# Denser packing of the diagonal field groups, a shared bf16 split of the bilinear matrices through a DRAM scratch, and a shorter start of the first block

A Trainium2 kernel in raw Bass, reviewed for correctness before it was run.

## The reference

~~~python
import numpy as np
import jax
import jax.numpy as jnp
def _softmax(x, axis=-1):
    return jax.nn.softmax(x, axis=axis)
def _gelu(x):
    return jax.nn.gelu(x, approximate=True)
def _silu(x):
    return jax.nn.silu(x)
def _sigmoid(x):
    return jax.nn.sigmoid(x)
def _layernorm(x, axis=-1, eps=1e-05):
    m = jnp.mean(x, axis=axis, keepdims=True)
    v = jnp.var(x, axis=axis, keepdims=True)
    return (x - m) / jnp.sqrt(v + eps)
def _scatter_add(tgt, idx, src, axis=0):
    return tgt.at[idx].add(src)
def _segment_sum(src, seg, n):
    return jax.ops.segment_sum(src, seg, n)
kernel_name = 'mk_dlrm_tower_d1_rec_r8_ef890d'
def setup_inputs(seed: int=0):
    np.random.seed(seed)
    _w = jnp.asarray
    def _rec_inputs():
        import jax
        import jax.numpy as jnp
        _tk = jax.random.key(seed)
        dense_ctx = jax.random.normal(jax.random.fold_in(_tk, 190), (2048, 16), jnp.float32)
        ids = jnp.stack([jax.random.randint(jax.random.fold_in(_tk, 200 + f), (2048,), 0, v, jnp.int32) for f, v in enumerate([12500, 12500, 12500, 125000, 1250, 1250, 125000, 12500, 1250, 1250, 125000, 1250, 1250, 1000, 12500, 1000, 1000, 125000, 1000, 12500, 1000, 1000, 12500, 1000, 12500, 1000, 1250, 125000, 12500, 12500, 1000, 12500, 12500, 1000, 12500, 125000, 1000, 1250, 1250, 12500])], axis=1)
        tbl_0 = 0.05 * jax.random.normal(jax.random.fold_in(_tk, 500 + 0), (12500, 32), jnp.float32)
        tbl_1 = 0.05 * jax.random.normal(jax.random.fold_in(_tk, 500 + 1), (12500, 32), jnp.float32)
        tbl_2 = 0.05 * jax.random.normal(jax.random.fold_in(_tk, 500 + 2), (12500, 32), jnp.float32)
        tbl_3 = 0.05 * jax.random.normal(jax.random.fold_in(_tk, 500 + 3), (125000, 32), jnp.float32)
        tbl_4 = 0.05 * jax.random.normal(jax.random.fold_in(_tk, 500 + 4), (1250, 32), jnp.float32)
        tbl_5 = 0.05 * jax.random.normal(jax.random.fold_in(_tk, 500 + 5), (1250, 32), jnp.float32)
        tbl_6 = 0.05 * jax.random.normal(jax.random.fold_in(_tk, 500 + 6), (125000, 32), jnp.float32)
        tbl_7 = 0.05 * jax.random.normal(jax.random.fold_in(_tk, 500 + 7), (12500, 32), jnp.float32)
        tbl_8 = 0.05 * jax.random.normal(jax.random.fold_in(_tk, 500 + 8), (1250, 32), jnp.float32)
        tbl_9 = 0.05 * jax.random.normal(jax.random.fold_in(_tk, 500 + 9), (1250, 32), jnp.float32)
        tbl_10 = 0.05 * jax.random.normal(jax.random.fold_in(_tk, 500 + 10), (125000, 32), jnp.float32)
        tbl_11 = 0.05 * jax.random.normal(jax.random.fold_in(_tk, 500 + 11), (1250, 32), jnp.float32)
        tbl_12 = 0.05 * jax.random.normal(jax.random.fold_in(_tk, 500 + 12), (1250, 32), jnp.float32)
        tbl_13 = 0.05 * jax.random.normal(jax.random.fold_in(_tk, 500 + 13), (1000, 32), jnp.float32)
        tbl_14 = 0.05 * jax.random.normal(jax.random.fold_in(_tk, 500 + 14), (12500, 32), jnp.float32)
        tbl_15 = 0.05 * jax.random.normal(jax.random.fold_in(_tk, 500 + 15), (1000, 32), jnp.float32)
        tbl_16 = 0.05 * jax.random.normal(jax.random.fold_in(_tk, 500 + 16), (1000, 32), jnp.float32)
        tbl_17 = 0.05 * jax.random.normal(jax.random.fold_in(_tk, 500 + 17), (125000, 32), jnp.float32)
        tbl_18 = 0.05 * jax.random.normal(jax.random.fold_in(_tk, 500 + 18), (1000, 32), jnp.float32)
        tbl_19 = 0.05 * jax.random.normal(jax.random.fold_in(_tk, 500 + 19), (12500, 32), jnp.float32)
        tbl_20 = 0.05 * jax.random.normal(jax.random.fold_in(_tk, 500 + 20), (1000, 32), jnp.float32)
        tbl_21 = 0.05 * jax.random.normal(jax.random.fold_in(_tk, 500 + 21), (1000, 32), jnp.float32)
        tbl_22 = 0.05 * jax.random.normal(jax.random.fold_in(_tk, 500 + 22), (12500, 32), jnp.float32)
        tbl_23 = 0.05 * jax.random.normal(jax.random.fold_in(_tk, 500 + 23), (1000, 32), jnp.float32)
        tbl_24 = 0.05 * jax.random.normal(jax.random.fold_in(_tk, 500 + 24), (12500, 32), jnp.float32)
        tbl_25 = 0.05 * jax.random.normal(jax.random.fold_in(_tk, 500 + 25), (1000, 32), jnp.float32)
        tbl_26 = 0.05 * jax.random.normal(jax.random.fold_in(_tk, 500 + 26), (1250, 32), jnp.float32)
        tbl_27 = 0.05 * jax.random.normal(jax.random.fold_in(_tk, 500 + 27), (125000, 32), jnp.float32)
        tbl_28 = 0.05 * jax.random.normal(jax.random.fold_in(_tk, 500 + 28), (12500, 32), jnp.float32)
        tbl_29 = 0.05 * jax.random.normal(jax.random.fold_in(_tk, 500 + 29), (12500, 32), jnp.float32)
        tbl_30 = 0.05 * jax.random.normal(jax.random.fold_in(_tk, 500 + 30), (1000, 32), jnp.float32)
        tbl_31 = 0.05 * jax.random.normal(jax.random.fold_in(_tk, 500 + 31), (12500, 32), jnp.float32)
        tbl_32 = 0.05 * jax.random.normal(jax.random.fold_in(_tk, 500 + 32), (12500, 32), jnp.float32)
        tbl_33 = 0.05 * jax.random.normal(jax.random.fold_in(_tk, 500 + 33), (1000, 32), jnp.float32)
        tbl_34 = 0.05 * jax.random.normal(jax.random.fold_in(_tk, 500 + 34), (12500, 32), jnp.float32)
        tbl_35 = 0.05 * jax.random.normal(jax.random.fold_in(_tk, 500 + 35), (125000, 32), jnp.float32)
        tbl_36 = 0.05 * jax.random.normal(jax.random.fold_in(_tk, 500 + 36), (1000, 32), jnp.float32)
        tbl_37 = 0.05 * jax.random.normal(jax.random.fold_in(_tk, 500 + 37), (1250, 32), jnp.float32)
        tbl_38 = 0.05 * jax.random.normal(jax.random.fold_in(_tk, 500 + 38), (1250, 32), jnp.float32)
        tbl_39 = 0.05 * jax.random.normal(jax.random.fold_in(_tk, 500 + 39), (12500, 32), jnp.float32)
        _rk = jax.random.fold_in(_tk, 7)
        W_top1 = 0.0354441 * jax.random.normal(jax.random.fold_in(_tk, 801), (796, 512), jnp.float32)
        W_top2 = 0.0441942 * jax.random.normal(jax.random.fold_in(_tk, 802), (512, 256), jnp.float32)
        W_top3 = 0.0625 * jax.random.normal(jax.random.fold_in(_tk, 803), (256, 1), jnp.float32)
        b_top1 = jnp.zeros((512,), jnp.float32)
        b_top2 = jnp.zeros((256,), jnp.float32)
        return (dense_ctx, ids, tbl_0, tbl_1, tbl_2, tbl_3, tbl_4, tbl_5, tbl_6, tbl_7, tbl_8, tbl_9, tbl_10, tbl_11, tbl_12, tbl_13, tbl_14, tbl_15, tbl_16, tbl_17, tbl_18, tbl_19, tbl_20, tbl_21, tbl_22, tbl_23, tbl_24, tbl_25, tbl_26, tbl_27, tbl_28, tbl_29, tbl_30, tbl_31, tbl_32, tbl_33, tbl_34, tbl_35, tbl_36, tbl_37, tbl_38, tbl_39, W_top1, b_top1, W_top2, b_top2, W_top3)
    dense_ctx, ids, tbl_0, tbl_1, tbl_2, tbl_3, tbl_4, tbl_5, tbl_6, tbl_7, tbl_8, tbl_9, tbl_10, tbl_11, tbl_12, tbl_13, tbl_14, tbl_15, tbl_16, tbl_17, tbl_18, tbl_19, tbl_20, tbl_21, tbl_22, tbl_23, tbl_24, tbl_25, tbl_26, tbl_27, tbl_28, tbl_29, tbl_30, tbl_31, tbl_32, tbl_33, tbl_34, tbl_35, tbl_36, tbl_37, tbl_38, tbl_39, W_top1, b_top1, W_top2, b_top2, W_top3 = _rec_inputs()
    def _L0_rec_setup():
        import jax, jax.numpy as jnp
        import numpy as np
        NUM_FIELDS = 40
        EMBED_DIM = 32
        BATCH = 512
        NUM_PAIRS = NUM_FIELDS * (NUM_FIELDS - 1) // 2
        key = jax.random.key(seed)
        k1, k2 = jax.random.split(key)
        inputs = jax.random.normal(k1, (BATCH, NUM_FIELDS, EMBED_DIM), dtype=jnp.float32)
        std = (2.0 / (EMBED_DIM + EMBED_DIM)) ** 0.5
        bilinear_matrices = jax.random.normal(k2, (NUM_PAIRS, EMBED_DIM, EMBED_DIM), dtype=jnp.float32) * std
        return {'inputs': inputs, 'bilinear_matrices': bilinear_matrices}
    _L0_rec_all = _L0_rec_setup()
    _L0_rec_in = {k: v for k, v in _L0_rec_all.items() if k in ('bilinear_matrices',)}
    del _L0_rec_all
    return {'dense_ctx': dense_ctx, 'ids': ids, 'tbl_0': tbl_0, 'tbl_1': tbl_1, 'tbl_2': tbl_2, 'tbl_3': tbl_3, 'tbl_4': tbl_4, 'tbl_5': tbl_5, 'tbl_6': tbl_6, 'tbl_7': tbl_7, 'tbl_8': tbl_8, 'tbl_9': tbl_9, 'tbl_10': tbl_10, 'tbl_11': tbl_11, 'tbl_12': tbl_12, 'tbl_13': tbl_13, 'tbl_14': tbl_14, 'tbl_15': tbl_15, 'tbl_16': tbl_16, 'tbl_17': tbl_17, 'tbl_18': tbl_18, 'tbl_19': tbl_19, 'tbl_20': tbl_20, 'tbl_21': tbl_21, 'tbl_22': tbl_22, 'tbl_23': tbl_23, 'tbl_24': tbl_24, 'tbl_25': tbl_25, 'tbl_26': tbl_26, 'tbl_27': tbl_27, 'tbl_28': tbl_28, 'tbl_29': tbl_29, 'tbl_30': tbl_30, 'tbl_31': tbl_31, 'tbl_32': tbl_32, 'tbl_33': tbl_33, 'tbl_34': tbl_34, 'tbl_35': tbl_35, 'tbl_36': tbl_36, 'tbl_37': tbl_37, 'tbl_38': tbl_38, 'tbl_39': tbl_39, 'W_top1': W_top1, 'b_top1': b_top1, 'W_top2': W_top2, 'b_top2': b_top2, 'W_top3': W_top3, 'L0_rec_bilinear_matrices': _L0_rec_in['bilinear_matrices']}
def reference(dense_ctx, ids, tbl_0, tbl_1, tbl_2, tbl_3, tbl_4, tbl_5, tbl_6, tbl_7, tbl_8, tbl_9, tbl_10, tbl_11, tbl_12, tbl_13, tbl_14, tbl_15, tbl_16, tbl_17, tbl_18, tbl_19, tbl_20, tbl_21, tbl_22, tbl_23, tbl_24, tbl_25, tbl_26, tbl_27, tbl_28, tbl_29, tbl_30, tbl_31, tbl_32, tbl_33, tbl_34, tbl_35, tbl_36, tbl_37, tbl_38, tbl_39, W_top1, b_top1, W_top2, b_top2, W_top3, L0_rec_bilinear_matrices):
    import jax
    import jax.numpy as jnp
    def _L0_rec_ref(inputs, bilinear_matrices):
        import jax, jax.numpy as jnp
        import numpy as np
        NUM_FIELDS = 40
        EMBED_DIM = 32
        BATCH = 512
        NUM_PAIRS = NUM_FIELDS * (NUM_FIELDS - 1) // 2
        num_fields = inputs.shape[1]
        iidx, jidx = jnp.triu_indices(num_fields, k=1)
        xi = inputs[:, iidx, :]
        xj = inputs[:, jidx, :]
        out = jnp.einsum('bpd,pde,bpe->bp', xi, bilinear_matrices, xj)
        return out
    e = jnp.stack([tbl_0[ids[:, 0]], tbl_1[ids[:, 1]], tbl_2[ids[:, 2]], tbl_3[ids[:, 3]], tbl_4[ids[:, 4]], tbl_5[ids[:, 5]], tbl_6[ids[:, 6]], tbl_7[ids[:, 7]], tbl_8[ids[:, 8]], tbl_9[ids[:, 9]], tbl_10[ids[:, 10]], tbl_11[ids[:, 11]], tbl_12[ids[:, 12]], tbl_13[ids[:, 13]], tbl_14[ids[:, 14]], tbl_15[ids[:, 15]], tbl_16[ids[:, 16]], tbl_17[ids[:, 17]], tbl_18[ids[:, 18]], tbl_19[ids[:, 19]], tbl_20[ids[:, 20]], tbl_21[ids[:, 21]], tbl_22[ids[:, 22]], tbl_23[ids[:, 23]], tbl_24[ids[:, 24]], tbl_25[ids[:, 25]], tbl_26[ids[:, 26]], tbl_27[ids[:, 27]], tbl_28[ids[:, 28]], tbl_29[ids[:, 29]], tbl_30[ids[:, 30]], tbl_31[ids[:, 31]], tbl_32[ids[:, 32]], tbl_33[ids[:, 33]], tbl_34[ids[:, 34]], tbl_35[ids[:, 35]], tbl_36[ids[:, 36]], tbl_37[ids[:, 37]], tbl_38[ids[:, 38]], tbl_39[ids[:, 39]]], axis=1)
    z = _L0_rec_ref(e, L0_rec_bilinear_matrices)
    z = z.reshape(z.shape[0], -1)
    h = jnp.concatenate([z, dense_ctx], axis=1)
    h = jnp.maximum(h @ W_top1 + b_top1, 0.0)
    h = jnp.maximum(h @ W_top2 + b_top2, 0.0)
    y = h @ W_top3
    return y
_drawn_inputs = setup_inputs
def setup_inputs(seed=0):
    import zlib
    import numpy as np
    out = dict(_drawn_inputs(seed))
    spreads = {'b_top1': (0.0, 0.1), 'b_top2': (0.0, 0.1)}
    factors = {'tbl_0': 3.61,
     'tbl_1': 3.386,
     'tbl_2': 3.526,
     'tbl_3': 2.959,
     'tbl_4': 3.321,
     'tbl_5': 3.053,
     'tbl_6': 3.507,
     'tbl_7': 3.286,
     'tbl_8': 3.058,
     'tbl_9': 2.919,
     'tbl_10': 3.248,
     'tbl_11': 3.709,
     'tbl_12': 2.937,
     'tbl_13': 3.263,
     'tbl_14': 3.271,
     'tbl_15': 3.343,
     'tbl_16': 3.243,
     'tbl_17': 3.098,
     'tbl_18': 3.487,
     'tbl_19': 3.305,
     'tbl_20': 3.114,
     'tbl_21': 3.394,
     'tbl_22': 3.265,
     'tbl_23': 2.93,
     'tbl_24': 3.34,
     'tbl_25': 3.438,
     'tbl_26': 3.048,
     'tbl_27': 3.448,
     'tbl_28': 3.141,
     'tbl_29': 3.269,
     'tbl_30': 3.333,
     'tbl_31': 2.957,
     'tbl_32': 3.35,
     'tbl_33': 3.215,
     'tbl_34': 3.229,
     'tbl_35': 3.202,
     'tbl_36': 3.547,
     'tbl_37': 3.339,
     'tbl_38': 3.284,
     'tbl_39': 3.098}
    for name, (base, spread) in spreads.items():
        noise = np.random.default_rng([zlib.crc32(name.encode()), seed]).standard_normal(out[name].shape)
        drawn = base * np.exp(spread * noise) if base else spread * noise
        out[name] = jnp.asarray(drawn.astype(out[name].dtype))
    for name, factor in factors.items():
        out[name] = (out[name] * factor).astype(out[name].dtype)
    return out
~~~

## The kernel before

This version passed the check below.

~~~python
from contextlib import ExitStack
import concourse.bass as bass
from concourse import mybir
F32, BF16, I32 = mybir.dt.float32, mybir.dt.bfloat16, mybir.dt.int32
ALU, ACT = mybir.AluOpType, mybir.ActivationFunctionType
P = 128
BATCH, FIELDS, D, DENSE = 2048, 40, 32, 16
HID1, HID2 = 512, 256
BLK = 256
NB = BATCH // BLK
BT = BLK // P
GF = P // D
NG = FIELDS // GF
DMA = 16
def plan():
    units = []
    for G in range(NG):
        for a in range(G):
            units.append((G, [GF * a + k for k in range(GF)]))
        units.append((G, [GF * G + k for k in range(GF - 1)]))
    G, fields = units[0]
    if len(units) % 2:
        units[0:1] = [(G, fields[:2]), (G, fields[2:])]
    return units
UNITS = plan()
NU = len(UNITS)
FIRST_CHUNK = [sum(len(f) for _, f in UNITS[:u]) for u in range(NU + 1)]
CHUNKS = FIRST_CHUNK[NU]
LAST_UNIT_OF = [max(u for u in range(NU) if UNITS[u][0] == G) for G in range(NG)]
FIRST_UNIT_OF = [min(u for u in range(NU) if UNITS[u][0] == G) for G in range(NG)]
LAST_USE_OF = [max(u for u in range(NU) if UNITS[u][1][0] // GF == g) for g in range(NG)]
SPAN = 8
ZCH = 4 * SPAN
ZT = -(-CHUNKS // ZCH)
H1T, H2T = HID1 // P, HID2 // P
HJ = H1T + H2T + 1
PIECE = 8
NP = -(-CHUNKS // PIECE)
RING = 5
LAPS = NG // RING
AHEAD = 4
TURN_AT = {g: FIRST_UNIT_OF[NG - 1] + 1 + 2 * g for g in range(AHEAD)}
TURN_AT |= {4: 3, 5: 7, 6: 12, 7: 18, 8: 25, 9: 33}
TURN_FIRST = {g: FIRST_UNIT_OF[g] - 2 for g in range(AHEAD, NG)}
PRE = 3
MLP_AT = [2, 3, 4, 5, 6, 7, 8]
def place(c):
    tile, r = divmod(c, ZCH)
    q, o = r % 4, r // 4
    return tile, q, o, o == 0, (o == SPAN - 1 or c + 4 >= CHUNKS)
def turns_in(first, last):
    out = {}
    for g in range(AHEAD, NG):
        out[(TURN_FIRST if first else TURN_AT)[g]] = (g, 0)
    if not last:
        for g in range(AHEAD):
            out[TURN_AT[g]] = (g, 1)
    return out
def tower(nc, ids, dense, tables, m_rows, w1, b1, w2, b2, w3, out):
    ctx = ExitStack()
    with ctx:
        def sb(name, shape, dt):
            return ctx.enter_context(nc.sbuf_tensor(name, shape, dt))
        def sem(name):
            return ctx.enter_context(nc.semaphore(name))
        ident = sb("ident", [P, P], F32)
        identb = sb("identb", [P, P], BF16)
        sel = sb("sel", [P, GF * (SPAN - 1) + 32], F32)
        pass1 = sb("pass1", [P, CHUNKS, P], BF16)
        pass2 = sb("pass2", [P, CHUNKS, P], BF16)
        m_in = sb("m_in", [P, 2, PIECE * P], F32)
        w1_sb = sb("w1_sb", [P, ZT, HID1], F32)
        w2_sb = sb("w2_sb", [P, H1T, HID2], F32)
        w3_sb = sb("w3_sb", [P, H2T], F32)
        b1_sb = sb("b1_sb", [P, H1T], F32)
        b2_sb = sb("b2_sb", [P, H2T], F32)
        idx_first = sb("idx_first", [P, BT, FIELDS], I32)
        idx = sb("idx", [P, LAPS, BT, FIELDS // LAPS], I32)
        rows = sb("rows", [P, RING, BT, P], F32)
        rest = sb("rest", [P, 2, BT, P], F32)
        parts = sb("parts", [P, 2, BT * GF, 4, D], BF16)
        xparts = sb("xparts", [P, FIELDS, BLK], BF16)
        xcols = sb("xcols", [P, NG, BLK], F32)
        prod = sb("prod", [P, 2, GF, BLK], F32)
        dpad = sb("dpad", [P, BT, 32], F32)
        z = sb("z", [P, ZT, BLK], F32)
        h1 = sb("h1", [P, H1T, BLK], F32)
        h2 = sb("h2", [P, H2T, BLK], F32)
        y = sb("y", [1, BLK], F32)
        Y = [ctx.enter_context(nc.psum_tensor(f"Y{k}", [P, GF, BLK], F32)) for k in range(2)]
        Z = [ctx.enter_context(nc.psum_tensor(f"Z{k}", [P, 512], F32)) for k in range(2)]
        turn = ctx.enter_context(nc.psum_tensor("turn", [P, 512], F32))
        H = ctx.enter_context(nc.psum_tensor("H", [P, 512], F32))
        turnb = turn[:, :].bitcast(BF16)
        s_zero = sem("s_zero")
        s_const = sem("s_const")
        s_idx_first = sem("s_idx_first")
        s_idx = [sem(f"s_idx{k}") for k in range(LAPS)]
        s_begun = sem("s_begun")
        s_rows = [sem(f"s_rows{k}") for k in range(RING)]
        s_hi = sem("s_hi")
        s_rest = sem("s_rest")
        s_mid = sem("s_mid")
        s_parts = sem("s_parts")
        s_turned = sem("s_turned")
        s_cols = sem("s_cols")
        s_y = sem("s_y")
        s_prod = sem("s_prod")
        s_z = sem("s_z")
        s_zs = sem("s_zs")
        s_h = sem("s_h")
        s_hs = sem("s_hs")
        s_min = [sem(f"s_min{k}") for k in range(2)]
        s_mh = sem("s_mh")
        s_mr = sem("s_mr")
        s_mm = sem("s_mm")
        s_m = sem("s_m")
        s_w = sem("s_w")
        s_dense = sem("s_dense")
        s_out = sem("s_out")
        block = ctx.enter_context(nc.Block())
        def some(value):
            return not isinstance(value, int) or value > 0
        def rows_by(n, g):
            return (n * LAPS + g // RING + 1) * GF * BT * DMA
        def pieces_by(u):
            return -(-FIRST_CHUNK[min(u, NU - 1) + 1] // PIECE)
        def piece(p):
            lo, hi = PIECE * p, min(PIECE * (p + 1), CHUNKS)
            return (pass1[:, lo:hi, :].rearrange("p c n -> p (c n)"), pass2[:, lo:hi, :].rearrange("p c n -> p (c n)"),
                    m_in[:, p % 2, 0:(hi - lo) * P])
        def pieces_at(u):
            done = pieces_by(AHEAD_PIECES + u - 1) if u >= 0 else 0
            return range(done, pieces_by(AHEAD_PIECES + u))
        AHEAD_PIECES = 4
        @block.sync
        def _(sp):
            def load_idx(n, lap):
                if not isinstance(n, int):
                    for k in range(RING):
                        sp.wait_ge(s_rows[k], rows_by(n - 1, lap * RING + k))
                w = FIELDS // LAPS
                src = ids.rearrange("(n t p) f -> p n t f", t=BT, p=P)
                if isinstance(n, int):
                    src = src[:, n, :, lap * w:(lap + 1) * w]
                else:
                    src = src[:, bass.ds(n, 1), :, lap * w:(lap + 1) * w].rearrange("p n t f -> p (n t) f")
                sp.dma_start(idx[:, lap, :, :], src).then_inc(s_idx[lap], DMA)
            def load_dense(n):
                if some(n * ZT):
                    sp.wait_ge(s_z, n * ZT)
                src = dense.rearrange("(n t p) f -> p n t f", t=BT, p=P)
                if isinstance(n, int):
                    src = src[:, n, :, :]
                else:
                    src = src[:, bass.ds(n, 1), :, :].rearrange("p n t f -> p (n t) f")
                sp.dma_start(dpad[:, :, 32 - DENSE:32], src).then_inc(s_dense, DMA)
            def store(n):
                sp.wait_ge(s_hs, (n + 1) * HJ)
                dst = out.rearrange("(n b) o -> n (b o)", b=BLK)
                if isinstance(n, int):
                    dst = dst[n:n + 1, :]
                else:
                    dst = dst[bass.ds(n, 1), :]
                sp.dma_start(dst, y[:, :]).then_inc(s_out, DMA)
            sp.dma_start(idx_first[:, :, :], ids[0:BLK, :].rearrange("(t p) f -> p t f", p=P)).then_inc(s_idx_first, DMA)
            for lap in range(LAPS):
                load_idx(1, lap)
            sp.wait_ge(s_const, 1)
            for p in range(NP):
                if p >= 2:
                    sp.wait_ge(s_m, p - 1)
                lo, hi = PIECE * P * p, min(PIECE * (p + 1), CHUNKS) * P
                for q in range(4):
                    sp.dma_start(m_in[D * q:D * (q + 1), p % 2, 0:hi - lo], m_rows[:, lo:hi])\
                      .then_inc(s_min[p % 2], DMA)
                if p == 2:
                    load_dense(0)
                if p == 8:
                    sp.dma_start(w1_sb[:, :, :], w1.rearrange("(t p) n -> p t n", p=P)).then_inc(s_w, DMA)
                    sp.dma_start(w2_sb[:, :, :], w2.rearrange("(t p) n -> p t n", p=P)).then_inc(s_w, DMA)
                    sp.dma_start(w3_sb[:, :], w3).then_inc(s_w, DMA)
                    sp.dma_start(b1_sb[:, :], b1).then_inc(s_w, DMA)
                    sp.dma_start(b2_sb[:, :], b2).then_inc(s_w, DMA)
            load_dense(1)
            with sp.Fori(0, NB - 2) as n:
                load_idx(n + 2, 0)
                store(n)
                load_idx(n + 2, 1)
                load_dense(n + 2)
            store(NB - 2)
            store(NB - 1)
            sp.wait_ge(s_out, NB * DMA)
        @block.gpsimd
        def _(pool):
            pool.memset(ident[:, :], 0.0).then_inc(s_zero, 1)
            pool.memset(identb[:, :], 0.0).then_inc(s_zero, 1)
            pool.memset(sel[:, :], 0.0).then_inc(s_zero, 1)
            pool.memset(dpad[:, :, 0:32 - DENSE], 0.0).then_inc(s_zero, 1)
            pool.wait_ge(s_zero, 4)
            for m in (ident, identb):
                pool.affine_select(out=m[:, :], in_=m[:, :], compare_op=ALU.not_equal, fill=1.0, base=0,
                                   pattern=[[-1, P]], channel_multiplier=1).then_inc(s_zero, 1)
            for s in range(GF):
                c = GF * (SPAN - 1) + s
                pool.wait_ge(s_zero, 6 + s)
                pool.memset(sel[D * s:D * (s + 1), c:c + 1], 1.0).then_inc(s_zero, 1)
            pool.wait_ge(s_zero, 6 + GF)
            pool.engine_nop().then_inc(s_const, 1)
            def gather(n):
                for lap in range(LAPS):
                    if isinstance(n, int):
                        pool.wait_ge(s_idx_first, DMA)
                    else:
                        pool.wait_ge(s_idx[lap], n * DMA)
                    for k in range(RING):
                        g = lap * RING + k
                        if some(2 * (n * NG + g - RING + 1)):
                            pool.wait_ge(s_turned, 2 * (n * NG + g - RING + 1))
                        pool.sem_inc(s_begun, 1)
                        for f in range(GF):
                            for t in range(BT):
                                at = GF * g + f if isinstance(n, int) else GF * k + f
                                which = idx_first[:, t, at:at + 1] if isinstance(n, int) else idx[:, lap, t, at:at + 1]
                                pool.indirect_dma_start(
                                    out=rows[:, k, t, D * f:D * (f + 1)], out_offset=None,
                                    in_=tables[GF * g + f],
                                    in_offset=bass.IndirectOffsetOnAxis(ap=which, axis=0),
                                ).then_inc(s_rows[k], DMA)
            gather(0)
            with pool.Fori(1, NB) as n:
                gather(n)
        @block.tensor
        def _(pe):
            def multiply(n, u, first):
                G, fields = UNITS[u]
                if some(n * NU + u - 1):
                    pe.wait_ge(s_prod, n * NU + u - 1)
                pe.wait_ge(s_cols, 2 * (n * NG + fields[0] // GF) + 1)
                if first:
                    pe.wait_ge(s_m, pieces_by(u))
                for k, i in enumerate(fields):
                    c = FIRST_CHUNK[u] + k
                    pe.matmul(Y[u % 2][:, k, :], pass1[:, c, :], xparts[:, i, :], start=True, stop=False)
                    last = pe.matmul(Y[u % 2][:, k, :], pass2[0:96, c, :], xparts[0:96, i, :],
                                     start=False, stop=True)
                last.then_inc(s_y, 1)
            def add_up(n, u):
                pe.wait_ge(s_prod, n * NU + u + 1)
                for k in range(len(UNITS[u][1])):
                    c = FIRST_CHUNK[u] + k
                    tile, q, o, start, stop = place(c)
                    final = tile == ZT - 1
                    bank = H if final else Z[tile % 2]
                    if c == ZCH * tile:
                        if final:
                            if some(n * HJ):
                                pe.wait_ge(s_hs, n * HJ)
                        elif tile < 2:
                            if some(n * ZT - ZT + tile + 5):
                                pe.wait_ge(s_zs, n * ZT - ZT + tile + 5)
                        else:
                            pe.wait_ge(s_zs, n * ZT + tile - 1)
                    last = pe.matmul(bank[32 * q:32 * q + 32, 0:BLK],
                                     sel[:, GF * (SPAN - 1 - o):GF * (SPAN - 1 - o) + 32],
                                     prod[:, u % 2, k, :], start=start, stop=stop)
                    if c % ZCH == ZCH - 1 or c == CHUNKS - 1:
                        last.then_inc(s_z, 1)
                    if final and q == 3 and start:
                        pe.wait_ge(s_dense, (n + 1) * DMA)
                        for t in range(BT):
                            pe.matmul(H[96:P, t * P:(t + 1) * P], dpad[:, t, :], ident[:, :],
                                      start=False, stop=False, skip_group_check=True)
            def turn_parts(n, g):
                gg = n * NG + g
                if some(2 * gg):
                    pe.wait_ge(s_cols, 2 * gg)
                pe.wait_ge(s_parts, gg + 1)
                for f in range(GF):
                    for t in range(BT):
                        last = pe.transpose(turnb[:, f * BLK + t * P:f * BLK + (t + 1) * P],
                                            parts[:, g % 2, t * GF + f, :, :].rearrange("p a d -> p (a d)"),
                                            identb[:, :])
                last.then_inc(s_turned, 1)
            def turn_rows(n, g):
                pe.wait_ge(s_cols, 2 * (n * NG + g) + 1)
                for t in range(BT):
                    last = pe.transpose(turn[:, t * P:(t + 1) * P], rows[:, g % RING, t, :], ident[:, :])
                last.then_inc(s_turned, 1)
            def mlp(n, j):
                if j == 0:
                    pe.wait_ge(s_zs, (n + 1) * ZT)
                else:
                    pe.wait_ge(s_hs, n * HJ + j)
                if j < H1T:
                    steps = [(w1_sb[:, k, j * P:(j + 1) * P], z[:, k, :]) for k in range(ZT)]
                elif j < H1T + H2T:
                    m = j - H1T
                    steps = [(w2_sb[:, k, m * P:(m + 1) * P], h1[:, k, :]) for k in range(H1T)]
                else:
                    steps = [(w3_sb[:, k:k + 1], h2[:, k, :]) for k in range(H2T)]
                for k, (w, x) in enumerate(steps):
                    last = pe.matmul(H[0:w.shape[1], 0:BLK], w, x, start=k == 0, stop=k == len(steps) - 1)
                last.then_inc(s_h, 1)
            def one_block(n, first, last):
                turns = turns_in(first, last)
                for u in range(NU):
                    multiply(n, u, first)
                    if u:
                        add_up(n, u - 1)
                    elif not first:
                        add_up(n - 1, NU - 1)
                    if u in turns:
                        g, ahead = turns[u]
                        turn_parts(n + ahead, g)
                    if u - 1 in turns:
                        g, ahead = turns[u - 1]
                        turn_rows(n + ahead, g)
                    if u in MLP_AT and not first:
                        mlp(n - 1, MLP_AT.index(u))
            pe.wait_ge(s_const, 1)
            for g in range(AHEAD):
                turn_parts(0, g)
                turn_rows(0, g)
            one_block(0, True, False)
            pe.wait_ge(s_w, 5 * DMA)
            with pe.Fori(1, NB - 1) as n:
                one_block(n, False, False)
            one_block(NB - 1, False, True)
            add_up(NB - 1, NU - 1)
            for j in range(HJ):
                mlp(NB - 1, j)
        @block.scalar
        def _(act):
            def high(n, g):
                gg = n * NG + g
                act.wait_ge(s_rows[g % RING], rows_by(n, g))
                if some(2 * gg - 3):
                    act.wait_ge(s_turned, 2 * gg - 3)
                src = rows[:, g % RING, :, :].rearrange("p t (f d) -> p (t f) d", d=D)
                for a in (0, 3):
                    last = act.activation(parts[:, g % 2, :, a, :], src, ACT.Copy)
                last.then_inc(s_hi, 1)
            def middle(n, g):
                act.wait_ge(s_rest, n * NG + g + 1)
                act.activation(parts[:, g % 2, :, 1, :],
                               rest[:, g % 2, :, :].rearrange("p t (f d) -> p (t f) d", d=D),
                               ACT.Copy).then_inc(s_mid, 1)
            def save_parts(n, g):
                act.wait_ge(s_turned, 2 * (n * NG + g) + 1)
                if some(n * NU - NU + LAST_USE_OF[g] + 1):
                    act.wait_ge(s_y, n * NU - NU + LAST_USE_OF[g] + 1)
                act.activation(xparts[:, GF * g:GF * (g + 1), :].rearrange("p f b -> p (f b)"),
                               turnb[:, :], ACT.Copy).then_inc(s_cols, 1)
            def save_rows(n, g):
                act.wait_ge(s_turned, 2 * (n * NG + g) + 2)
                if some(n * NU - NU + LAST_UNIT_OF[g] + 1):
                    act.wait_ge(s_prod, n * NU - NU + LAST_UNIT_OF[g] + 1)
                act.activation(xcols[:, g, :], turn[:, 0:BLK], ACT.Copy).then_inc(s_cols, 1)
            def save_z(n, tile):
                act.wait_ge(s_z, n * ZT + tile + 1)
                if tile < ZT - 1:
                    if some(n * HJ - HJ + H1T):
                        act.wait_ge(s_h, n * HJ - HJ + H1T)
                bank = H if tile == ZT - 1 else Z[tile % 2]
                act.activation(z[:, tile, :], bank[:, 0:BLK], ACT.Copy).then_inc(s_zs, 1)
            def save_h(n, j):
                act.wait_ge(s_h, n * HJ + j + 1)
                if j < H1T:
                    act.activation(h1[:, j, :], H[:, 0:BLK], ACT.Relu, bias=b1_sb[:, j:j + 1]).then_inc(s_hs, 1)
                elif j < H1T + H2T:
                    m = j - H1T
                    act.activation(h2[:, m, :], H[:, 0:BLK], ACT.Relu, bias=b2_sb[:, m:m + 1]).then_inc(s_hs, 1)
                else:
                    if some(n * DMA):
                        act.wait_ge(s_out, n * DMA)
                    act.activation(y[:, :], H[0:1, 0:BLK], ACT.Copy).then_inc(s_hs, 1)
            def tiles_done(u):
                return [t for t in range(ZT) if FIRST_CHUNK[u] < min(ZCH * (t + 1), CHUNKS) <= FIRST_CHUNK[u + 1]]
            def pieces(u):
                for p in pieces_at(u):
                    one, two, raw = piece(p)
                    act.wait_ge(s_min[p % 2], (p // 2 + 1) * GF * DMA)
                    act.activation(one, raw, ACT.Copy).then_inc(s_mh, 1)
                    act.wait_ge(s_mr, p + 1)
                    act.activation(two, raw, ACT.Copy).then_inc(s_mm, 1)
            def one_block(n, first, last):
                turns = turns_in(first, last)
                for u in range(NU):
                    if first:
                        pieces(u)
                    if u + PRE in turns:
                        g, ahead = turns[u + PRE]
                        high(n + ahead, g)
                        middle(n + ahead, g)
                    if u:
                        for t in tiles_done(u - 1):
                            save_z(n, t)
                    elif not first:
                        save_z(n - 1, ZT - 1)
                    if u in turns:
                        g, ahead = turns[u]
                        save_parts(n + ahead, g)
                    if u - 1 in turns:
                        g, ahead = turns[u - 1]
                        save_rows(n + ahead, g)
                    if u in MLP_AT and not first:
                        save_h(n - 1, MLP_AT.index(u))
            pieces(-1)
            for g in range(AHEAD):
                high(0, g)
                middle(0, g)
                save_parts(0, g)
                save_rows(0, g)
            one_block(0, True, False)
            act.wait_ge(s_w, 5 * DMA)
            with act.Fori(1, NB - 1) as n:
                one_block(n, False, False)
            one_block(NB - 1, False, True)
            save_z(NB - 1, ZT - 1)
            for j in range(HJ):
                save_h(NB - 1, j)
        @block.vector
        def _(dve):
            def left(n, g):
                dve.wait_ge(s_hi, n * NG + g + 1)
                dve.tensor_tensor(rest[:, g % 2, :, :].rearrange("p t (f d) -> p (t f) d", d=D),
                                  rows[:, g % RING, :, :].rearrange("p t (f d) -> p (t f) d", d=D),
                                  parts[:, g % 2, :, 0, :], ALU.subtract).then_inc(s_rest, 1)
            def low(n, g):
                dve.wait_ge(s_mid, n * NG + g + 1)
                dve.tensor_tensor(parts[:, g % 2, :, 2, :],
                                  rest[:, g % 2, :, :].rearrange("p t (f d) -> p (t f) d", d=D),
                                  parts[:, g % 2, :, 1, :], ALU.subtract).then_inc(s_parts, 1)
            def products(n, u):
                G, fields = UNITS[u]
                k = len(fields)
                dve.wait_ge(s_y, n * NU + u + 1)
                dve.wait_ge(s_cols, 2 * (n * NG + G) + 2)
                dve.tensor_tensor(prod[:, u % 2, 0:k, :], Y[u % 2][:, 0:k, :],
                                  xcols[:, G:G + 1, :].to_broadcast([P, k, BLK]), ALU.mult).then_inc(s_prod, 1)
            def pieces(u):
                for p in pieces_at(u):
                    one, two, raw = piece(p)
                    dve.wait_ge(s_mh, p + 1)
                    dve.tensor_tensor(raw, raw, one, ALU.subtract).then_inc(s_mr, 1)
                    dve.wait_ge(s_mm, p + 1)
                    dve.tensor_tensor(one[96:P], raw[96:P], two[96:P], ALU.subtract).then_inc(s_m, 1)
            def one_block(n, first, last):
                turns = turns_in(first, last)
                for u in range(NU):
                    if first:
                        pieces(u)
                    if u + PRE in turns:
                        g, ahead = turns[u + PRE]
                        left(n + ahead, g)
                    if u + PRE - 1 in turns:
                        g, ahead = turns[u + PRE - 1]
                        low(n + ahead, g)
                    products(n, u)
            pieces(-1)
            for g in range(AHEAD):
                left(0, g)
                low(0, g)
            one_block(0, True, False)
            with dve.Fori(1, NB - 1) as n:
                one_block(n, False, False)
            one_block(NB - 1, False, True)
def kernel(**inputs):
    import numpy as np
    import concourse.bacc as bacc
    from concourse.bass_utils import run_bass_kernel_spmd
    def pair(i, j):
        return i * (2 * FIELDS - i - 1) // 2 + j - i - 1
    bil = np.asarray(inputs["L0_rec_bilinear_matrices"])
    m_rows = np.zeros((D, CHUNKS, GF, D), bil.dtype)
    top1 = np.asarray(inputs["W_top1"])
    w1 = np.zeros((ZT * P, HID1), top1.dtype)
    c = 0
    for G, fields in UNITS:
        for i in fields:
            tile, q, o, _, _ = place(c)
            for s in range(GF):
                j = GF * G + s
                if j > i:
                    m_rows[:, c, s, :] = bil[pair(i, j)]
                    w1[tile * P + 32 * q + GF * o + s] = top1[pair(i, j)]
            c += 1
    pairs = FIELDS * (FIELDS - 1) // 2
    w1[ZT * P - DENSE:] = top1[pairs:]
    nc = bacc.Bacc("TRN2", target_bir_lowering=False, num_devices=1)
    arrays = {}
    def give(name, a):
        a = np.ascontiguousarray(a)
        arrays[name] = a
        return nc.dram_tensor(name, a.shape, mybir.dt.from_np(a.dtype), kind="ExternalInput").ap()
    args = [
        give("ids", inputs["ids"]), give("dense_ctx", inputs["dense_ctx"]),
        [give(f"tbl_{f}", inputs[f"tbl_{f}"]) for f in range(FIELDS)],
        give("m_rows", m_rows.reshape(D, CHUNKS * GF * D)), give("w1", w1),
        give("b1", np.asarray(inputs["b_top1"]).reshape(H1T, P).T), give("w2", inputs["W_top2"]),
        give("b2", np.asarray(inputs["b_top2"]).reshape(H2T, P).T),
        give("w3", np.asarray(inputs["W_top3"]).reshape(H2T, P).T),
        nc.dram_tensor("out_0", (BATCH, 1), F32, kind="ExternalOutput").ap(),
    ]
    tower(nc, *args)
    r = run_bass_kernel_spmd(nc, [arrays], core_ids=[0])
    return r.results[0]["out_0"]
~~~

## The change

The six pairs inside each group of four fields now fill two chunks instead of three, so 200 chunks replace 210; one pair is used transposed and each 32-row output quadrant may have its own moving field. Each bilinear matrix is loaded once across 128 partitions, split into three bf16 parts there, stored to a DRAM scratch and fanned out into `pass1` and `pass2` by DMA. In the first block only group 0 is turned before the units begin. Groups 1 to 5 are turned just ahead of their first unit, and the Vector engine runs `products` before the split of the next rows.

~~~diff
--- before.py
+++ after.py
@@ -15,49 +15,60 @@
 def plan():
     units = []
     for G in range(NG):
         for a in range(G):
-            units.append((G, [GF * a + k for k in range(GF)]))
-        units.append((G, [GF * G + k for k in range(GF - 1)]))
-    G, fields = units[0]
+            units.append((G, a, [[(0, GF, GF * a + k)] for k in range(GF)]))
+        i = GF * G
+        one = [(0, 1, i + 3), (1, 2, i), (2, 3, i), (3, 4, i + 1)]
+        two = [(0, 2, None), (2, 3, i + 1), (3, 4, i + 2)]
+        units.append((G, G, [one, two]))
     if len(units) % 2:
-        units[0:1] = [(G, fields[:2]), (G, fields[2:])]
+        units[0:1] = [(0, 0, [c]) for c in units[0][2]]
     return units
 UNITS = plan()
 NU = len(UNITS)
-FIRST_CHUNK = [sum(len(f) for _, f in UNITS[:u]) for u in range(NU + 1)]
+FIRST_CHUNK = [sum(len(c) for _, _, c in UNITS[:u]) for u in range(NU + 1)]
 CHUNKS = FIRST_CHUNK[NU]
 LAST_UNIT_OF = [max(u for u in range(NU) if UNITS[u][0] == G) for G in range(NG)]
 FIRST_UNIT_OF = [min(u for u in range(NU) if UNITS[u][0] == G) for G in range(NG)]
-LAST_USE_OF = [max(u for u in range(NU) if UNITS[u][1][0] // GF == g) for g in range(NG)]
+LAST_USE_OF = [max(u for u in range(NU) if UNITS[u][1] == g) for g in range(NG)]
 SPAN = 8
 ZCH = 4 * SPAN
 ZT = -(-CHUNKS // ZCH)
 H1T, H2T = HID1 // P, HID2 // P
 HJ = H1T + H2T + 1
-PIECE = 8
-NP = -(-CHUNKS // PIECE)
+QUARTERS = P // D
+PIECES = [8] + [32] * ((CHUNKS - 8) // 32)
+PIECE_AT = [sum(PIECES[:p]) for p in range(len(PIECES) + 1)]
+NP = len(PIECES)
+WIDE = max(PIECES) // QUARTERS * P
+assert PIECE_AT[NP] == CHUNKS and not any(n % QUARTERS for n in PIECES)
 RING = 5
 LAPS = NG // RING
 AHEAD = 4
+PRE = 3
 TURN_AT = {g: FIRST_UNIT_OF[NG - 1] + 1 + 2 * g for g in range(AHEAD)}
 TURN_AT |= {4: 3, 5: 7, 6: 12, 7: 18, 8: 25, 9: 33}
-TURN_FIRST = {g: FIRST_UNIT_OF[g] - 2 for g in range(AHEAD, NG)}
-PRE = 3
+LATE = 6
+TURN_FIRST = {g: FIRST_UNIT_OF[g] - (1 if g < LATE else 3) for g in range(1, NG)}
 MLP_AT = [2, 3, 4, 5, 6, 7, 8]
 def place(c):
     tile, r = divmod(c, ZCH)
     q, o = r % 4, r // 4
     return tile, q, o, o == 0, (o == SPAN - 1 or c + 4 >= CHUNKS)
-def turns_in(first, last):
-    out = {}
-    for g in range(AHEAD, NG):
-        out[(TURN_FIRST if first else TURN_AT)[g]] = (g, 0)
-    if not last:
-        for g in range(AHEAD):
-            out[TURN_AT[g]] = (g, 1)
-    return out
-def tower(nc, ids, dense, tables, m_rows, w1, b1, w2, b2, w3, out):
+class Turns:
+    def __init__(self, first, last):
+        self.high, self.low, self.parts, self.rows = {}, {}, {}, {}
+        at = [(g, 0, TURN_FIRST[g]) for g in TURN_FIRST] if first else [(g, 0, TURN_AT[g]) for g in range(AHEAD, NG)]
+        if not last:
+            at += [(g, 1, TURN_AT[g]) for g in range(AHEAD)]
+        for g, ahead, u in at:
+            late = first and not ahead and g < LATE
+            self.high[u if late else u - PRE] = (g, ahead)
+            self.low[u if late else u - PRE + 1] = (g, ahead)
+            self.parts[u] = (g, ahead)
+            self.rows[u if late else u + 1] = (g, ahead)
+def tower(nc, ids, dense, tables, m_wide, w1, b1, w2, b2, w3, out):
     ctx = ExitStack()
     with ctx:
         def sb(name, shape, dt):
             return ctx.enter_context(nc.sbuf_tensor(name, shape, dt))
@@ -67,9 +78,11 @@
         identb = sb("identb", [P, P], BF16)
         sel = sb("sel", [P, GF * (SPAN - 1) + 32], F32)
         pass1 = sb("pass1", [P, CHUNKS, P], BF16)
         pass2 = sb("pass2", [P, CHUNKS, P], BF16)
-        m_in = sb("m_in", [P, 2, PIECE * P], F32)
+        m_in = sb("m_in", [P, 2, WIDE], F32)
+        m_parts = sb("m_parts", [P, 2, 3, WIDE], BF16)
+        m_split = nc.dram_tensor("m_split", (NP, P, 3, WIDE), BF16, kind="Internal").ap()
         w1_sb = sb("w1_sb", [P, ZT, HID1], F32)
         w2_sb = sb("w2_sb", [P, H1T, HID2], F32)
         w3_sb = sb("w3_sb", [P, H2T], F32)
         b1_sb = sb("b1_sb", [P, H1T], F32)
@@ -113,27 +126,21 @@
         s_min = [sem(f"s_min{k}") for k in range(2)]
         s_mh = sem("s_mh")
         s_mr = sem("s_mr")
         s_mm = sem("s_mm")
-        s_m = sem("s_m")
+        s_ml = sem("s_ml")
+        s_ms = [sem(f"s_ms{k}") for k in range(2)]
+        s_m = [sem(f"s_m{p}") for p in range(NP)]
         s_w = sem("s_w")
         s_dense = sem("s_dense")
         s_out = sem("s_out")
         block = ctx.enter_context(nc.Block())
         def some(value):
             return not isinstance(value, int) or value > 0
         def rows_by(n, g):
             return (n * LAPS + g // RING + 1) * GF * BT * DMA
-        def pieces_by(u):
-            return -(-FIRST_CHUNK[min(u, NU - 1) + 1] // PIECE)
-        def piece(p):
-            lo, hi = PIECE * p, min(PIECE * (p + 1), CHUNKS)
-            return (pass1[:, lo:hi, :].rearrange("p c n -> p (c n)"), pass2[:, lo:hi, :].rearrange("p c n -> p (c n)"),
-                    m_in[:, p % 2, 0:(hi - lo) * P])
         def pieces_at(u):
-            done = pieces_by(AHEAD_PIECES + u - 1) if u >= 0 else 0
-            return range(done, pieces_by(AHEAD_PIECES + u))
-        AHEAD_PIECES = 4
+            return [u + 2] if 0 <= u + 2 < NP else []
         @block.sync
         def _(sp):
             def load_idx(n, lap):
                 if not isinstance(n, int):
@@ -166,18 +173,28 @@
             sp.dma_start(idx_first[:, :, :], ids[0:BLK, :].rearrange("(t p) f -> p t f", p=P)).then_inc(s_idx_first, DMA)
             for lap in range(LAPS):
                 load_idx(1, lap)
             sp.wait_ge(s_const, 1)
+            def load_piece(p):
+                w = PIECES[p] // QUARTERS * P
+                at = PIECE_AT[p] // QUARTERS * P
+                sp.dma_start(m_in[:, p % 2, 0:w], m_wide[:, at:at + w]).then_inc(s_min[p % 2], DMA)
+            load_piece(0)
+            load_piece(1)
+            load_dense(0)
             for p in range(NP):
-                if p >= 2:
-                    sp.wait_ge(s_m, p - 1)
-                lo, hi = PIECE * P * p, min(PIECE * (p + 1), CHUNKS) * P
-                for q in range(4):
-                    sp.dma_start(m_in[D * q:D * (q + 1), p % 2, 0:hi - lo], m_rows[:, lo:hi])\
-                      .then_inc(s_min[p % 2], DMA)
-                if p == 2:
-                    load_dense(0)
-                if p == 8:
+                w = PIECES[p] // QUARTERS * P
+                sp.wait_ge(s_ml, p + 1)
+                sp.dma_start(m_split[p, :, :, 0:w], m_parts[:, p % 2, :, 0:w]).then_inc(s_ms[p % 2], DMA)
+                if p + 2 < NP:
+                    load_piece(p + 2)
+                sp.wait_ge(s_ms[p % 2], (p // 2 + 1) * DMA)
+                for weights, row, part in ((pass1, 0, 0), (pass2, 0, 1), (pass1, 1, 0), (pass2, 1, 1),
+                                           (pass1, 2, 0), (pass2, 2, 1), (pass1, 3, 2)):
+                    dst = weights[D * row:D * (row + 1), PIECE_AT[p]:PIECE_AT[p + 1], :]
+                    sp.dma_start(dst.rearrange("d (q c) n -> d q (c n)", q=QUARTERS),
+                                 m_split[p, :, part, 0:w].rearrange("(q d) n -> d q n", d=D)).then_inc(s_m[p], DMA)
+                if p == 3:
                     sp.dma_start(w1_sb[:, :, :], w1.rearrange("(t p) n -> p t n", p=P)).then_inc(s_w, DMA)
                     sp.dma_start(w2_sb[:, :, :], w2.rearrange("(t p) n -> p t n", p=P)).then_inc(s_w, DMA)
                     sp.dma_start(w3_sb[:, :], w3).then_inc(s_w, DMA)
                     sp.dma_start(b1_sb[:, :], b1).then_inc(s_w, DMA)
@@ -232,23 +249,29 @@
                 gather(n)
         @block.tensor
         def _(pe):
             def multiply(n, u, first):
-                G, fields = UNITS[u]
+                G, a, chunks = UNITS[u]
                 if some(n * NU + u - 1):
                     pe.wait_ge(s_prod, n * NU + u - 1)
-                pe.wait_ge(s_cols, 2 * (n * NG + fields[0] // GF) + 1)
-                if first:
-                    pe.wait_ge(s_m, pieces_by(u))
-                for k, i in enumerate(fields):
+                pe.wait_ge(s_cols, 2 * (n * NG + a) + 1)
+                for k, chunk in enumerate(chunks):
                     c = FIRST_CHUNK[u] + k
-                    pe.matmul(Y[u % 2][:, k, :], pass1[:, c, :], xparts[:, i, :], start=True, stop=False)
-                    last = pe.matmul(Y[u % 2][:, k, :], pass2[0:96, c, :], xparts[0:96, i, :],
-                                     start=False, stop=True)
+                    if first and c in PIECE_AT:
+                        p = PIECE_AT.index(c)
+                        pe.wait_ge(s_m[p], 7 * DMA)
+                    for s0, s1, i in chunk:
+                        x = xparts[:, GF * a if i is None else i, :]
+                        last = pe.matmul(Y[u % 2][D * s0:D * s1, k, :], pass1[:, c, D * s0:D * s1], x,
+                                         start=True, stop=i is None)
+                    for s0, s1, i in chunk:
+                        if i is not None:
+                            last = pe.matmul(Y[u % 2][D * s0:D * s1, k, :], pass2[0:96, c, D * s0:D * s1],
+                                             xparts[0:96, i, :], start=False, stop=True)
                 last.then_inc(s_y, 1)
             def add_up(n, u):
                 pe.wait_ge(s_prod, n * NU + u + 1)
-                for k in range(len(UNITS[u][1])):
+                for k in range(len(UNITS[u][2])):
                     c = FIRST_CHUNK[u] + k
                     tile, q, o, start, stop = place(c)
                     final = tile == ZT - 1
                     bank = H if final else Z[tile % 2]
@@ -302,27 +325,26 @@
                 for k, (w, x) in enumerate(steps):
                     last = pe.matmul(H[0:w.shape[1], 0:BLK], w, x, start=k == 0, stop=k == len(steps) - 1)
                 last.then_inc(s_h, 1)
             def one_block(n, first, last):
-                turns = turns_in(first, last)
+                turns = Turns(first, last)
                 for u in range(NU):
                     multiply(n, u, first)
                     if u:
                         add_up(n, u - 1)
                     elif not first:
                         add_up(n - 1, NU - 1)
-                    if u in turns:
-                        g, ahead = turns[u]
+                    if u in turns.parts:
+                        g, ahead = turns.parts[u]
                         turn_parts(n + ahead, g)
-                    if u - 1 in turns:
-                        g, ahead = turns[u - 1]
+                    if u in turns.rows:
+                        g, ahead = turns.rows[u]
                         turn_rows(n + ahead, g)
                     if u in MLP_AT and not first:
                         mlp(n - 1, MLP_AT.index(u))
             pe.wait_ge(s_const, 1)
-            for g in range(AHEAD):
-                turn_parts(0, g)
-                turn_rows(0, g)
+            turn_parts(0, 0)
+            turn_rows(0, 0)
             one_block(0, True, False)
             pe.wait_ge(s_w, 5 * DMA)
             with pe.Fori(1, NB - 1) as n:
                 one_block(n, False, False)
@@ -378,41 +400,43 @@
             def tiles_done(u):
                 return [t for t in range(ZT) if FIRST_CHUNK[u] < min(ZCH * (t + 1), CHUNKS) <= FIRST_CHUNK[u + 1]]
             def pieces(u):
                 for p in pieces_at(u):
-                    one, two, raw = piece(p)
-                    act.wait_ge(s_min[p % 2], (p // 2 + 1) * GF * DMA)
-                    act.activation(one, raw, ACT.Copy).then_inc(s_mh, 1)
+                    w = PIECES[p] // QUARTERS * P
+                    act.wait_ge(s_min[p % 2], (p // 2 + 1) * DMA)
+                    if p >= 2:
+                        act.wait_ge(s_ms[p % 2], p // 2 * DMA)
+                    act.activation(m_parts[:, p % 2, 0, 0:w], m_in[:, p % 2, 0:w], ACT.Copy).then_inc(s_mh, 1)
                     act.wait_ge(s_mr, p + 1)
-                    act.activation(two, raw, ACT.Copy).then_inc(s_mm, 1)
+                    act.activation(m_parts[:, p % 2, 1, 0:w], m_in[:, p % 2, 0:w], ACT.Copy).then_inc(s_mm, 1)
             def one_block(n, first, last):
-                turns = turns_in(first, last)
+                turns = Turns(first, last)
                 for u in range(NU):
                     if first:
                         pieces(u)
-                    if u + PRE in turns:
-                        g, ahead = turns[u + PRE]
+                    if u in turns.high:
+                        g, ahead = turns.high[u]
                         high(n + ahead, g)
                         middle(n + ahead, g)
                     if u:
                         for t in tiles_done(u - 1):
                             save_z(n, t)
                     elif not first:
                         save_z(n - 1, ZT - 1)
-                    if u in turns:
-                        g, ahead = turns[u]
+                    if u in turns.parts:
+                        g, ahead = turns.parts[u]
                         save_parts(n + ahead, g)
-                    if u - 1 in turns:
-                        g, ahead = turns[u - 1]
+                    if u in turns.rows:
+                        g, ahead = turns.rows[u]
                         save_rows(n + ahead, g)
                     if u in MLP_AT and not first:
                         save_h(n - 1, MLP_AT.index(u))
+            pieces(-2)
             pieces(-1)
-            for g in range(AHEAD):
-                high(0, g)
-                middle(0, g)
-                save_parts(0, g)
-                save_rows(0, g)
+            high(0, 0)
+            middle(0, 0)
+            save_parts(0, 0)
+            save_rows(0, 0)
             one_block(0, True, False)
             act.wait_ge(s_w, 5 * DMA)
             with act.Fori(1, NB - 1) as n:
                 one_block(n, False, False)
@@ -432,37 +456,39 @@
                 dve.tensor_tensor(parts[:, g % 2, :, 2, :],
                                   rest[:, g % 2, :, :].rearrange("p t (f d) -> p (t f) d", d=D),
                                   parts[:, g % 2, :, 1, :], ALU.subtract).then_inc(s_parts, 1)
             def products(n, u):
-                G, fields = UNITS[u]
-                k = len(fields)
+                G, _, chunks = UNITS[u]
+                k = len(chunks)
                 dve.wait_ge(s_y, n * NU + u + 1)
                 dve.wait_ge(s_cols, 2 * (n * NG + G) + 2)
                 dve.tensor_tensor(prod[:, u % 2, 0:k, :], Y[u % 2][:, 0:k, :],
                                   xcols[:, G:G + 1, :].to_broadcast([P, k, BLK]), ALU.mult).then_inc(s_prod, 1)
             def pieces(u):
                 for p in pieces_at(u):
-                    one, two, raw = piece(p)
+                    w = PIECES[p] // QUARTERS * P
+                    raw = m_in[:, p % 2, 0:w]
                     dve.wait_ge(s_mh, p + 1)
-                    dve.tensor_tensor(raw, raw, one, ALU.subtract).then_inc(s_mr, 1)
+                    dve.tensor_tensor(raw, raw, m_parts[:, p % 2, 0, 0:w], ALU.subtract).then_inc(s_mr, 1)
                     dve.wait_ge(s_mm, p + 1)
-                    dve.tensor_tensor(one[96:P], raw[96:P], two[96:P], ALU.subtract).then_inc(s_m, 1)
+                    dve.tensor_tensor(m_parts[:, p % 2, 2, 0:w], raw, m_parts[:, p % 2, 1, 0:w],
+                                      ALU.subtract).then_inc(s_ml, 1)
             def one_block(n, first, last):
-                turns = turns_in(first, last)
+                turns = Turns(first, last)
                 for u in range(NU):
                     if first:
                         pieces(u)
-                    if u + PRE in turns:
-                        g, ahead = turns[u + PRE]
+                    products(n, u)
+                    if u in turns.high:
+                        g, ahead = turns.high[u]
                         left(n + ahead, g)
-                    if u + PRE - 1 in turns:
-                        g, ahead = turns[u + PRE - 1]
+                    if u in turns.low:
+                        g, ahead = turns.low[u]
                         low(n + ahead, g)
-                    products(n, u)
+            pieces(-2)
             pieces(-1)
-            for g in range(AHEAD):
-                left(0, g)
-                low(0, g)
+            left(0, 0)
+            low(0, 0)
             one_block(0, True, False)
             with dve.Fori(1, NB - 1) as n:
                 one_block(n, False, False)
             one_block(NB - 1, False, True)
@@ -475,18 +501,22 @@
     bil = np.asarray(inputs["L0_rec_bilinear_matrices"])
     m_rows = np.zeros((D, CHUNKS, GF, D), bil.dtype)
     top1 = np.asarray(inputs["W_top1"])
     w1 = np.zeros((ZT * P, HID1), top1.dtype)
-    c = 0
-    for G, fields in UNITS:
-        for i in fields:
+    for u, (G, _, chunks) in enumerate(UNITS):
+        for k, chunk in enumerate(chunks):
+            c = FIRST_CHUNK[u] + k
             tile, q, o, _, _ = place(c)
-            for s in range(GF):
-                j = GF * G + s
-                if j > i:
-                    m_rows[:, c, s, :] = bil[pair(i, j)]
-                    w1[tile * P + 32 * q + GF * o + s] = top1[pair(i, j)]
-            c += 1
+            for s0, s1, i in chunk:
+                for s in range(s0, s1):
+                    j = GF * G + s
+                    if i is not None:
+                        at = pair(min(i, j), max(i, j))
+                        m_rows[:, c, s, :] = bil[at] if i < j else bil[at].T
+                        w1[tile * P + 32 * q + GF * o + s] = top1[at]
+    m_wide = np.concatenate([
+        m_rows[:, a:b].reshape(D, QUARTERS, -1).transpose(1, 0, 2).reshape(P, -1)
+        for a, b in zip(PIECE_AT, PIECE_AT[1:])], axis=1)
     pairs = FIELDS * (FIELDS - 1) // 2
     w1[ZT * P - DENSE:] = top1[pairs:]
     nc = bacc.Bacc("TRN2", target_bir_lowering=False, num_devices=1)
     arrays = {}
@@ -496,9 +526,9 @@
         return nc.dram_tensor(name, a.shape, mybir.dt.from_np(a.dtype), kind="ExternalInput").ap()
     args = [
         give("ids", inputs["ids"]), give("dense_ctx", inputs["dense_ctx"]),
         [give(f"tbl_{f}", inputs[f"tbl_{f}"]) for f in range(FIELDS)],
-        give("m_rows", m_rows.reshape(D, CHUNKS * GF * D)), give("w1", w1),
+        give("m_wide", m_wide), give("w1", w1),
         give("b1", np.asarray(inputs["b_top1"]).reshape(H1T, P).T), give("w2", inputs["W_top2"]),
         give("b2", np.asarray(inputs["b_top2"]).reshape(H2T, P).T),
         give("w3", np.asarray(inputs["W_top3"]).reshape(H2T, P).T),
         nc.dram_tensor("out_0", (BATCH, 1), F32, kind="ExternalOutput").ap(),
~~~

## The check

The check is the build for the chip, then a run in the instruction-level simulator with its race detector on. The run must end, and the outputs must be finite and agree with the reference within bounds. The ways it can end:

A. it passes
B. a data race: two accesses to the same memory (SBUF, PSUM or DRAM) that nothing orders, a PSUM bank conflict among them
C. a semaphore race: a wait that different increments can meet, or an increment or clear that is not ordered with a wait and can change what the wait sees
D. deadlock or hang: instructions wait on each other for ever, whether the build finds the cycle, the simulator stops, or the run times out
E. NaN or inf turns up in an output or on the way
F. wrong values: finite, but they differ from the reference by more than the check allows
G. a read of memory that was never written or still holds another tile's data, or an access out of bounds
H. the build refuses the kernel: no space, an operand or instruction that the hardware rules do not allow, or a check of the builder such as low-precision accumulation
I. the chip stops the program with an error

## The review, before the run

**Plan and indices.** There are 45 off-diagonal units of 4 chunks and 10 diagonal units of 2, so 200 chunks. The 55 units are odd, so the first is split and NU = 56, which keeps the `u % 2` parity across blocks. PIECES = [8] + 6×[32] gives `PIECE_AT` 0, 8, 40, 72, 104, 136, 168, 200.

`one` and `two` cover (0,3), (0,1), (0,2), (1,3), (1,2), (2,3), each once. For s=0 with partner i+3, `bil[at].T` is the right orientation.

ZT stays 7. The last tile has 8 chunks, so q=3 reaches rows 96–103, clear of the dense rows 112–127. `LAST_USE_OF` by `a` is right, because every diagonal field and the `None` operand lie in group G.

**PSUM bits.** Y holds two k per bank. Within a chunk each quadrant that has a field gets one `start=True` and then one `start=False`, and the chunk closes before the next k starts. The PSUM page puts the clear at bank × quadrant, so starts on other quadrants do no harm. `add_up` already held four such groups open in one bank. The `None` matmul writes zeros to partitions 0–63, so `products` reads nothing unwritten. K=96 with M=32 is a new combination, but K=96 and 32-column outputs at 0/32/64/96 were each used before.

**Split pipeline.**
- `m_in[p%2]`: `load_piece(p + 2)` follows `sp.wait_ge(s_ml, p + 1)`. DVE's last read raises that, and DVE had waited on `s_mm`, so ACT's reads are covered too.
- `m_parts[p%2]`: ACT waits `s_ms[p % 2] >= p // 2 * DMA`, exactly the stores of p-2 and earlier. DVE's writes follow through `s_mh` and `s_mm`.
- `m_split[p]`: the store is awaited with `(p // 2 + 1) * DMA` before the seven reads. Piece 0 writes and reads only 256 columns.
- `s_m[p]`: seven DMAs, 112, against `7 * DMA`. Every piece start is some chunk c, so no wait is skipped.
- `pass2` rows 96–127 are never written; every read is `pass2[0:96, …]`.
- The layout q·32+d agrees in `m_wide`, in `"(q d) n -> d q n"` and in `"d (q c) n -> d q (c n)"`.

No semaphore has two DMAs in flight that an intermediate wait could confuse.

**Turn schedule, the place deserving the least trust.**
- First-block parts fall at u = 1, 3, 6, 10, 15, 19, 26, 34, 43, then 47, 49, 51, 53. `high`, `low` and `rows` have no colliding keys and keep groups in order.
- First units are 2, 4, 7, 11, 16, 22, 29, 37, 46, so each group's `save_rows` comes before `products` needs it.
- Late turn at u: PE runs `multiply(u)`, DVE `products(u)` then `left`, ACT `middle`, DVE `low`, PE `turn_parts`, ACT `save_parts`, PE `turn_rows`. Nothing in that chain waits on a later step.
- Steady state, u=0: ACT's `middle(n,4)` now waits on `products(n,0)`. That needs `multiply(n,0)`, which needs only `s_prod` and group 0, turned in the previous block. `save_z(n-1, 6)` is not in that path.
- Ring: `high(1,3)` at u=50 needs `s_turned >= 18` for its gather, reached at u=35, and 23 for `parts`, reached by `turn_parts(1,1)` at u=49.
- Pieces 2–6 run at u=0–4. Unit 4 needs only `s_m[1]`.

**Reuse elsewhere.** `prod` is safe because `add_up(u-2)` precedes `multiply(u)` on PE. `rest` is last read by `low`, after `s_mid`. `xparts` is guarded by `s_y` and `xcols` by `s_prod`. Z, H and `turn` keep their waits, with tile ends recomputed at units 10, 19, 27, 36, 44, 53, 55.

**Space.** SBUF comes to about 207,760 bytes per partition, from about 200,600 before. The Trainium skill's SBUF page gives about 208 KiB (212,992) usable, so roughly 5 KB remain. PSUM is still eight banks.

**Numerics.** The products retained are the same: Mh·(xh+xm+xl) + Ml·xh + Mm·(xh+xm+xl). Empty slots are zero weights against zero W1 rows.

Chances: A 0.87, B 0.03, C 0.01, D 0.03, E 0.01, F 0.02, G 0.01, H 0.02, I 0.00.
Forecast: A.

## The result

The version passed the check.

## Why

The version passed. No run with a part left out is shown, so each slip named below is argued from the code and marked not run.

**`m_parts` and `m_in`, two slots each.** `load_piece(p + 2)` is issued before the store of piece p is known to have landed. `m_parts` is protected by the Scalar engine's own wait, `act.wait_ge(s_ms[p % 2], p // 2 * DMA)`. For p = 2 it asks for 16, which only the store of piece 0 can supply. The Vector engine's writes follow through `s_mh` and `s_mm`. The `s_ms` wait keeps piece p+2 from being written over bytes the store is still reading.

**The DRAM scratch.** `sp.wait_ge(s_ms[p % 2], (p // 2 + 1) * DMA)` stands between the store to `m_split[p]` and the seven loads that read it. Being on one queue would not order them. Every piece has its own region, so no region is used again.

**One semaphore per piece.** SP does not wait on `s_m` for the seven fan-out loads before it goes on. `s_m = [sem(f"s_m{p}") ...]` gives each piece 7 × 16 = 112 increments against `7 * DMA`. The piece starts 0, 8, 40, 72, 104, 136 and 168 are all chunk numbers, so `c in PIECE_AT` meets each.

**Quadrant groups in Y.** In each chunk every quadrant that has a field gets its `start=True` matmul and then its `start=False` one, and a `None` quadrant gets its single matmul, before the next `k` in the same bank starts. On a chip, running all first passes for two `k` before the second passes would let the later start clear the earlier group's bits, and its second pass would overwrite (not run). The `None` part writes zeros to partitions 0–63. Unit 1 is the first user of `Y[1]`, so without that part `products` would read PSUM never written (not run).

**Turn schedule.** On the Vector engine `products(n, u)` stands before `left` and `low`. Groups 1 to 5 do the whole turn in the unit before their first, so the wait of `products` in the first unit for `s_cols` at 2G + 2 can be met. With an offset of 0 instead of 1, `products` would wait for a count that needs `low`, later in the same queue, and the kernel would stop there (not run).

**First-block pieces.** SP's loop waits only on `s_ml` and `s_ms`. From piece 3 on, the `s_ml` increments stand behind `products(0, 0)` to `products(0, 3)` in the Vector queue. Those units use chunks 0 to 7, so of the pieces they need only `s_m[0]`, whose loads SP issues before it waits for piece 1. The piece waits at u = 0 to 4 therefore close no cycle.

**Values.** For `(0, 1, i + 3)` the field is the larger index, so `bil[at].T` is needed. Without `.T`, the ten such pairs would give finite wrong terms (not run). The three-part split keeps the same products as before.

**Space.** The tensors add up to 207,760 bytes per partition. A third slot for `m_in` and `m_parts` would add 10,240 and exceed the 212,992 that the review cites.

The evidence does not settle the margin to the bounds or whether the change saves time.

## On a chip

A simulator pass leaves open how the narrow second-pass matmuls (96 rows by 32 columns) and the DRAM round trip run on silicon, and how long they take; nothing shown covers that. The Trainium skill's TensorE and PSUM pages do support two things the code leans on: matmuls complete in program order, so the single increment on `last` is enough, and on trn2 the clear was measured per bank and quadrant.

## The review in hindsight

The forecast of A was right. The deciding steps were the split pipeline, worked out with counts (`p // 2 * DMA` against the stores, 112 against `7 * DMA`), and the turn schedule, listed unit by unit with the chain from `multiply(u)` to `turn_rows`.

The u = 0 case in the steady state was also closed properly: `middle(n,4)` now waits behind `products(n,0)`, and the review showed that this needs only `multiply(n,0)`, whose inputs come from the previous block.

One gap is real but small. "Pieces 2–6 run at u=0–4. Unit 4 needs only `s_m[1]`" shows when the pieces are needed. It does not show that ACT and DVE, blocked in `pieces(u)`, must be released. That needs two further facts, which the code shows: SP's loop waits only on `s_ml` and `s_ms`, and the products that stand before a piece in the Vector queue (units 0 to 3) need no piece but piece 0.

The review also did not say how tight the late turn is: an offset of one unit is the smallest that works with `products` placed before `left`.

## What to carry to other kernels

When data goes through a DRAM scratch, look for two waits: one between the store and the loads that read it, and one before the staging slot is written again. Give each batch of DMAs that may be in flight together its own semaphore and wait for the full count.

When work on one engine's queue is reordered, take each wait and check that its increment does not depend on something later in the same queue. When a PSUM tile is filled quadrant by quadrant, check that each group closes before another start in the same bank and quadrant, and that every partition read has been written.
